# A change to a kernel

A Trainium2 kernel in raw Bass. Each change is traced through the code before it is run; then its result is given, and at the end why.

## The inputs

The reference program's inputs, by name, type and shape:

~~~text
x: float32 [32, 128, 128]
cond_1024: float32 [32, 128]
L0_cond_W_z: float32 [128, 128]
L0_cond_U_z: float32 [128, 128]
L0_cond_C_z: float32 [128, 128]
L0_cond_b_z: float32 [128]
L0_cond_W_r: float32 [128, 128]
L0_cond_U_r: float32 [128, 128]
L0_cond_C_r: float32 [128, 128]
L0_cond_b_r: float32 [128]
L0_cond_W: float32 [128, 128]
L0_cond_U: float32 [128, 128]
L0_cond_C: float32 [128, 128]
L0_cond_b: float32 [128]
L0_attn_W_in: float32 [128, 648]
L0_attn_conv_w: float32 [384, 16]
L0_attn_conv_b: float32 [384]
L0_attn_dt_bias: float32 [8]
L0_attn_A_log: float32 [8]
L0_attn_D: float32 [8]
L0_attn_init_states: float32 [8, 32, 64]
L0_attn_norm_w: float32 [256]
L0_attn_W_out: float32 [256, 128]
L0_attn_W_nl: float32 [128, 128]
L0_attn_b_nl: float32 [128]
L0_cond2_WQ_w: float32 [128, 1024]
L0_cond2_WQ_b: float32 [1024]
L0_cond2_WK_w: float32 [128, 1024]
L0_cond2_WK_b: float32 [1024]
L0_cond2_WV_w: float32 [128, 1024]
L0_cond2_WV_b: float32 [1024]
L0_cond2_WO_w: float32 [1024, 128]
L0_cond2_WO_b: float32 [128]
L0_ffn_router_kernel_DE: float32 [128, 8]
L0_ffn_kernel_gating_EDF: float32 [8, 128, 256]
L0_ffn_kernel_up_EDF: float32 [8, 128, 256]
L0_ffn_kernel_down_EFD: float32 [8, 256, 128]
L1_cond_Wx: float32 [128, 512]
L1_cond_Wh: float32 [128, 512]
L1_cond_b: float32 [512]
L1_attn_wq: float32 [128, 128]
L1_attn_bq: float32 [128]
L1_attn_wk: float32 [128, 128]
L1_attn_bk: float32 [128]
L1_attn_wv: float32 [128, 128]
L1_attn_bv: float32 [128]
L1_attn_wo: float32 [128, 128]
L1_attn_bo: float32 [128]
L1_attn_rel_bias: float32 [32, 16]
L1_cond2_Wx: float32 [128, 512]
L1_cond2_Wh: float32 [128, 512]
L1_cond2_b: float32 [512]
L1_ffn_sw1: float32 [128, 256]
L1_ffn_sw2: float32 [128, 256]
L1_ffn_sw3: float32 [256, 128]
L1_ffn_ew1: float32 [8, 128, 256]
L1_ffn_ew2: float32 [8, 128, 256]
L1_ffn_ew3: float32 [8, 256, 128]
L1_ffn_rw: float32 [128, 8]
L1_ffn_rb: float32 [8]
~~~

## The kernel

This version passes the check below. Parts that the changes do not touch are left out, as marked.

~~~python
import concourse.bass as bass
from concourse import mybir
from contextlib import ExitStack
from itertools import chain
import struct
F32 = mybir.dt.float32
F32R = mybir.dt.float32r
BF16 = mybir.dt.bfloat16
ALU = mybir.AluOpType
ACT = mybir.ActivationFunctionType
AX = mybir.AxisListType
NB, T, D = 32, 128, 128
class Signals:
    def __init__(self, nc, ctx):
        self.nc, self.ctx = nc, ctx
        self.sems, self.value, self.place = {}, {}, {}
        self.counting = True
    def sem(self, name):
        if name not in self.sems:
            self.sems[name] = self.ctx.enter_context(self.nc.semaphore("s_" + name))
        return self.sems[name]
    def inc(self, name, *key, by=1):
        self.value[name] = self.value.get(name, 0) + by
        if self.counting:
            self.place[(name, *key)] = self.value[name]
        return self.sem(name), by
    def dma(self, name, *key):
        return self.inc(name, *key, by=16)
    def at(self, name, *key):
        if self.counting:
            return self.sem(name), 1
        return self.sem(name), self.place[(name, *key)]
    def emit(self):
        self.counting, self.value = False, {}
class Tally:
    def matmul(self, *a, **k):
        return self
    transpose = activation = tensor_tensor = tensor_scalar = scalar_tensor_tensor = matmul
    tensor_copy = tensor_reduce = reciprocal = memset = affine_select = matmul
    dma_start = wait_ge = then_inc = nop = matmul
def weave(*lanes):
    lanes = [x if isinstance(x, tuple) else (x, 1) for x in lanes]
    while lanes:
        for lane in list(lanes):
            for _ in range(lane[1]):
                try:
                    next(lane[0])
                except StopIteration:
                    lanes.remove(lane)
                    break
def bc(ap, axis, n):
    a = ap.unsqueeze(axis)
    shape = list(a.shape)
    shape[axis] = n
    return a.broadcast_to(shape)
def mm(e, out, lhsT, rhs, start, stop):
    return e.matmul(out, lhsT, rhs, start=start, stop=stop, skip_group_check=True)
def mm3(e, out, a, b, start, stop):
    mm(e, out, a[0], b[0], start, False)
    mm(e, out, a[0], b[1], False, False)
    return mm(e, out, a[1], b[0], False, stop)
def mmh(e, out, o, w, h):
    for j in range(0, 128, 32):
        last = mm(e, out[j:j + 32, o:o + 32], w[:, j:j + 32], h, False, True)
    return last
def act(e, out, in_, func, bias=0.0, scale=1.0):
    return e.activation(out, in_, func, bias=bias, scale=scale)
def stt(e, out, a, s, b, op0, op1):
    return e.scalar_tensor_tensor(out=out, in0=a, scalar=s, in1=b, op0=op0, op1=op1)
def ts(e, out, a, s1, op0, s2=None, op1=None):
    if op1 is None:
        return e.tensor_scalar(out, a, s1, None, op0)
    return e.tensor_scalar(out, a, s1, s2, op0, op1)
def red(e, out, a, op):
    return e.tensor_reduce(out, a, axis=AX.X, op=op)
def sel(e, out, in_, op, fill, base, pattern, cm):
    return e.affine_select(out=out, in_=in_, compare_op=op, fill=fill, base=base, pattern=pattern, channel_multiplier=cm)
def col(v):
    return v.rearrange("(p o) -> p o", o=1)
def flat(t, un):
    return t[:, un[0]:un[0] + len(un), :].rearrange("p b t -> p (b t)")
UNITS = [list(range(i, i + 4)) for i in range(0, NB, 4)]
PAIRS = [list(range(i, i + 2)) for i in range(0, NB, 2)]
GATES = ("L0_cond_W_z", "L0_cond_W_r", "L0_cond_W", "L0_cond_U_z", "L0_cond_U_r", "L0_cond_U",
# ... lines 85 to 91 stand in the diff
A_LEAD, A_PROJ, A_VAL, A_TURN, A_OUT = 15, 31, 2, 5, 12
MIX_K, MIX_T = (0, 28), (24, 0)
ROUTE_TURN = 9
APREP_BEAT = 132
def program(nc, I, out):
    with ExitStack() as ctx:
        k = Kernel(nc, ctx, I, out)
        for engine in (k.tensor, k.scalar, k.vector, k.gpsimd, k.sync):
            engine(Tally())
        k.sig.emit()
        block = ctx.enter_context(nc.Block())
        block.tensor(k.tensor)
        block.scalar(k.scalar)
        block.vector(k.vector)
        block.gpsimd(k.gpsimd)
        block.sync(k.sync)
class Kernel:
    def __init__(self, nc, ctx, I, out):
        self.nc, self.ctx, self.I, self.out = nc, ctx, I, out
        self.sig = Signals(nc, ctx)
        self.at, self.inc, self.dma = self.sig.at, self.sig.inc, self.sig.dma
        sb = self.sb
        self.X = sb("X", [128, NB, T])
        self.G = sb("G", [128, NB, T])
        self.bank = [ctx.enter_context(nc.psum_tensor(f"B{i}", [128, 512], F32)) for i in range(8)]
        with nc.sbuf_tensor("spare", [128, 5120], F32) as self.spare:
            pass
        self.wr = [[sb(f"wr{i}{j}", [128, 768], F32R) for j in range(2)] for i in range(2)]
        self.gr = [[sb(f"gr{i}{j}", [128, 512], F32R) for j in range(2)] for i in range(2)]
        self.hr = [[sb(f"hr{i}{j}", [128, 512], F32R) for j in range(2)] for i in range(4)]
        with nc.sbuf_tensor("work", [128, 74 * 256], F32) as self.work:
            pass
        self.wres = sb("wres", [128, 14, 768], F32R)
        sb("worktail", [128, 74 * 256 - 14 * 768])
        self.catt = sb("catt", [128, 36 * 256])
        self.lay_constants()
        self.lay_gru()
        self.lay_mamba()
        self.lay_cond2()
        self.lay_moe()
        self.lay_lstm()
        self.lay_attn()
    def sb(self, name, shape, dt=F32):
        return self.ctx.enter_context(self.nc.sbuf_tensor(name, shape, dt))
    def area(self, base, shape, dt=F32):
        n = 1
        for s in shape[1:]:
            n *= s
        words = n if dt == F32 else (n + 1) // 2
        t, at = base
        assert at + words <= t.shape[1], (at, words, t.shape)
        base[1] = at + words
        v = t[0:shape[0], at:at + words]
        if dt != F32:
            v = v.bitcast(dt)
        if len(shape) == 3:
            v = v.rearrange("p (a b) -> p a b", b=shape[2])
        elif len(shape) == 4:
            v = v.rearrange("p (a b c) -> p a b c", b=shape[2], c=shape[3])
        return v
    def then(self, e, instruction, name, *key):
        instruction.then_inc(*self.inc(name, *key))
        e.wait_ge(*self.at(name, *key))
    def tensor(self, e):
        self.load_pe(e)
        weave(self.gru_pe(e), self.mprep_pe(e))
        weave((self.mdt_pe(e), 2), chain(self.mamba_pe(e, 0), self.cprep_pe(e)), self.mamba_pe(e, 1), self.conv_pe(e))
        weave(self.cond2_pe(e, 0), self.cond2_pe(e, 1))
        self.mix_pe(e, 0)
        self.attn_pe(e)
        self.mix_pe(e, 1)
    def scalar(self, e):
        self.load_act(e)
        weave(self.gru_act(e), self.mprep_act(e))
        weave((self.mdt_act(e), 2), chain(self.mamba_act(e, 0), self.cprep_act(e)), self.mamba_act(e, 1), self.conv_act(e))
        self.cprep_end_act(e)
        weave(self.cond2_act(e, 0), self.cond2_act(e, 1))
        self.mix_act(e, 0)
        self.attn_act(e)
        self.mix_act(e, 1)
# ... lines 172 to 212 left out
        at, inc, then = self.at, self.inc, self.then
# ... lines 214 to 222 left out
        inc, then = self.inc, self.then
# ... lines 224 to 256 left out
        at, inc = self.at, self.inc
# ... lines 258 to 269 left out
    def load_act(self, e):
        at, inc = self.at, self.inc
# ... lines 272 to 276 left out
        for u in range(0, 8, 2):
            e.wait_ge(*at("xt", u))
            act(e, flat(self.X, UNITS[u]), self.bank[2 + u % 4][:], ACT.Copy).then_inc(*inc("xin.act", u))
    def load_dve(self, e):
        at, inc = self.at, self.inc
        for u in range(1, 8, 2):
            e.wait_ge(*at("xt", u))
            e.tensor_copy(flat(self.X, UNITS[u]), self.bank[2 + u % 4][:]).then_inc(*inc("xin.dve", u))
# ... lines 285 to 307 left out
    def gru_inputs_pe(self, e, g, odd):
        at = self.at
        xq = self.X[:, :, 8 * g + odd:8 * g + 8:2]
# ... lines 311 to 319 left out
        at, inc, gw = self.at, self.inc, self.gw
# ... lines 321 to 329 left out
        for _ in self.gru_inputs_pe(e, 0, 0):
# ... lines 331 to 358 left out
        for _ in range(n):
# ... lines 360 to 368 left out
        at, inc, th = self.at, self.inc, self.gth
# ... lines 370 to 385 left out
    def gru_dve(self, e):
        at, inc, gw, gb, th = self.at, self.inc, self.gw, self.gb, self.gth
# ... lines 388 to 397 left out
        for t in range(T):
# ... lines 399 to 401 left out
            stt(e, self.grh[:], th[:, 1, :], 1.0, hp, ALU.add, ALU.mult).then_inc(*inc("gru.rh", t))
            e.wait_ge(*at("gru.tz", t))
            stt(e, self.gq[:], th[:, 0, :], -1.0, hp, ALU.add, ALU.mult).then_inc(*inc("gru.q", t))
            e.wait_ge(*at("gru.hh", t))
            stt(e, self.gzh[:], th[:, 0, :], 1.0, self.ghh[:], ALU.add, ALU.mult).then_inc(*inc("gru.k", t))
# ... lines 407 to 409 left out
            stt(e, hn, self.gq[:], -0.5, self.gzh[:], ALU.mult, ALU.add).then_inc(*inc("gru.h", t))
            yield
    def gru_pool(self, e):
        at, inc = self.at, self.inc
        rest = self.late_constants_pool(e)
        for t in range(T):
# ... lines 416 to 419 left out
            if t in (60, 64, 68):
                x = t - 60
                e.wait_ge(*at("mprep.dve", "id32"))
                e.tensor_tensor(self.tap[:, x * NT // 4:(x + 4) * NT // 4, :], bc(self.id32[:], 1, NT),
                                bc(self.cwp[:, x:x + 4, :].rearrange("p x m -> p (x m)"), 2, 32), ALU.mult).then_inc(
                    *inc("conv.tap"))
            yield
    def lay_mamba(self):
# ... lines 428 to 433 left out
        self.cw = sb("cw", [128, 3, 16])
# ... lines 435 to 441 left out
        self.cwp = sb("cwp", [128, 12, NT // 4])
        self.id32 = sb("id32", [128, 32])
        self.tap = self.area([self.work, 74 * 256 - 96 * NT], [128, 3 * NT, 32])
        w = [self.spare, 0]
        self.XR = [self.area(w, [128, 16, 127 + NT // 4]) for _ in range(2)]
        w = [self.work, 0]
        ar = lambda *s, dt=F32: self.area(w, list(s), dt)
        self.cvb = [ar(128, 3, 512) for _ in range(4)]
        self.c0b = [ar(128, 512) for _ in range(3)]
        self.XP = [ar(128, 4, 144) for _ in range(3)]
# ... lines 452 to 461 left out
    def mprep_load(self, e):
        I = self.I
        pairs = [(self.win[:], I["L0_attn_W_in"]),
# ... lines 465 to 467 left out
                 (self.cw[:], I["L0_attn_conv_w"].rearrange("(c p) k -> p c k", p=128)),
# ... lines 469 to 479 left out
        for g in range(4):
            pairs.append((self.cwp[32 * g:32 * g + 32, :, :], taps[:, :, NT // 4 * g:NT // 4 * (g + 1)]))
# ... lines 482 to 484 left out
        for _ in range(T - 6):
# ... lines 486 to 491 left out
        for _ in range(14):
# ... lines 493 to 495 left out
        for _ in range(T - 20):
# ... lines 497 to 499 left out
    def mprep_dve(self, e):
        at, inc = self.at, self.inc
        for _ in range(8):
# ... lines 503 to 508 left out
        e.wait_ge(*at("const", "ident"))
        for c in range(2):
            ts(e, self.dg[:, c, :], self.ident[:], self.dcol[:, c:c + 1], ALU.mult)
            yield
        red(e, self.id32[:], self.ident[:].rearrange("p (j m) -> p m j", j=4), ALU.add).then_inc(*inc("mprep.dve", "id32"))
        for _ in range(6):
            yield
        e.wait_ge(*at("mprep.act", "A"))
        ts(e, self.alog[:], self.alog[:], -1.0, ALU.mult).then_inc(*inc("mprep.dve", "A"))
    def mdt_pe(self, e):
        at, B = self.at, self.bank[0]
        e.wait_ge(*at("gru.g", T - 1))
        e.wait_ge(*at("mprep.dve", "A"))
        e.wait_ge(*at("mprep.act", "h0"))
        P = B[:, 0:256].rearrange("p (b h) -> p b h", h=8)
        for b in range(NB):
            last = mm(e, P[:, b, :], self.G[:, b, :], self.win[:, 640:648], True, True)
        last.then_inc(*self.inc("mdt.pe", "x"))
        for _ in range(12):
            yield
        e.wait_ge(*at("mdt.dve", "a"))
        e.wait_ge(*at("const", "tri"))
        P2 = B[:, 256:512].rearrange("p (b h) -> p b h", h=8)
        mm(e, P2, self.tri[:], self.adt, True, True).then_inc(*self.inc("mdt.pe", "c"))
    def mdt_act(self, e):
        at = self.at
        e.wait_ge(*at("mdt.dve", "e"))
        act(e, self.q1, self.q1, ACT.Exp).then_inc(*self.inc("mdt.act", "e"))
        for _ in range(12):
            yield
        e.wait_ge(*at("mdt.pe", "c"))
        P2 = self.bank[0][:, 256:512].rearrange("p (b h) -> p b h", h=8)
        act(e, self.ec, P2, ACT.Exp).then_inc(*self.inc("mdt.act", "c"))
    def mdt_dve(self, e):
        at, then = self.at, self.then
        P = self.bank[0][:, 0:256].rearrange("p (b h) -> p b h", h=8)
        x, ex, z, q, a = self.dth, self.q1, self.q2, self.q3, self.adt
        e.wait_ge(*at("mdt.pe", "x"))
        then(e, e.tensor_tensor(x, P, bc(self.dtb[:], 1, NB), ALU.add), "mdt.dve", "x")
        stt(e, ex, x, -1.0, x, ALU.mult, ALU.min).then_inc(*self.inc("mdt.dve", "e"))
        yield
        e.wait_ge(*at("mdt.act", "e"))
        then(e, ts(e, z, ex, 2.0, ALU.add), "mdt.dve", "z2")
        then(e, e.reciprocal(z, z), "mdt.dve", "zr")
        yield
        then(e, e.tensor_tensor(z, z, ex, ALU.mult), "mdt.dve", "z")
        then(e, e.tensor_tensor(ex, z, z, ALU.mult), "mdt.dve", "zz")
        then(e, ts(e, q, ex, 1 / 19, ALU.mult, 1 / 17, ALU.add), "mdt.dve", "q")
        for k in (15, 13, 11, 9, 7, 5, 3, 1):
            then(e, e.tensor_tensor(q, q, ex, ALU.mult), "mdt.dve", "qm", k)
            then(e, ts(e, q, q, 1.0 / k, ALU.add), "mdt.dve", "qa", k)
            yield
        e.tensor_tensor(q, q, z, ALU.mult)
        then(e, ts(e, x, x, 0.0, ALU.max, 0.5, ALU.mult), "mdt.dve", "xp")
        then(e, e.tensor_tensor(x, x, q, ALU.add), "mdt.dve", "dt")
        yield
        then(e, e.tensor_tensor(a, x, bc(self.alog[:], 1, NB), ALU.mult), "mdt.dve", "ah")
        ts(e, a, a, 2.0, ALU.mult).then_inc(*self.inc("mdt.dve", "a"))
        yield
    def conv_pe(self, e):
        at, inc = self.at, self.inc
        BI, BT = self.bank[6], self.bank[7]
        e.wait_ge(*at("gru.g", T - 1))
        e.wait_ge(*at("mprep.dve", "A"))
        e.wait_ge(*at("conv.tap"))
        def inputs(n):
            if n:
                e.wait_ge(*at("conv.x", n - 1))
            mm(e, BI[:], self.win[:, 256 + n % 3 * 128:384 + n % 3 * 128], flat(self.G, UNITS[n // 3]), True, True).then_inc(
                *inc("conv.in", n))
        inputs(0)
        yield
        for n in range(24):
            if n < 23:
                inputs(n + 1)
            yield
            e.wait_ge(*at(f"conv.r{n % 2}", n))
            if n:
                e.wait_ge(*at("conv.b", n - 1))
            for m in range(NT // 4):
                for j in range(4):
                    last = mm(e, BT[32 * j:32 * j + 32, :], self.tap[:, NT // 4 * (4 * (n % 3) + j) + m, :],
                              self.XR[n % 2][:, 4 * j:4 * j + 4, m:m + 128], m == 0, m == NT // 4 - 1)
                if m < NT // 4 - 1:
                    yield
            last.then_inc(*inc("conv.taps", n))
            yield
            if n % 3 == 2:
                yield
    def conv_act(self, e):
        at, inc = self.at, self.inc
        BI, BT = self.bank[6], self.bank[7]
        def taps_out(n):
            u, c = n // 3, n % 3
            e.wait_ge(*at("conv.taps", n))
            if u >= 4 and c == 0:
# ... lines 605 to 611 stand in the diff
        e.wait_ge(*at("conv.pad"))
# ... lines 613 to 619 stand in the diff
        inputs(0)
        yield
        n = 0
        for u in range(8):
            for c in range(3):
                if n:
                    taps_out(n - 1)
                if n >= 2:
                    tanh(n - 2)
                yield
                if n < 23:
                    inputs(n + 1)
                for _ in range(3):
                    yield
                n += 1
            yield
        taps_out(n - 1)
        tanh(n - 2)
        for _ in range(4):
            yield
        tanh(n - 1)
    def conv_dve(self, e):
        at, inc = self.at, self.inc
        def silu(n):
            u, c, th = n // 3, n % 3, self.cth[n % 2]
            cv, C0 = self.cvb[u % 4], self.c0b[u % 3]
            e.wait_ge(*at("conv.th", n))
            if c < 2:
                stt(e, cv[:, c, :], th, 1.0, cv[:, c, :], ALU.add, ALU.mult).then_inc(*inc("conv.silu", n))
            else:
                if u >= 3:
                    e.wait_ge(*at(f"mw{(u - 3) % 2}.pe", "y", (u - 3) // 2 * 4 + 3))
                stt(e, C0[0:64, :], th[64:128, :], 1.0, cv[64:128, c, :], ALU.add, ALU.mult).then_inc(*inc("conv.silu", "C"))
                stt(e, cv[0:64, c, :], th[0:64, :], 1.0, cv[0:64, c, :], ALU.add, ALU.mult).then_inc(*inc("conv.silu", n))
        for _ in range(5):
            yield
# ... lines 656 to 673 stand in the diff
        yield
    def conv_sp(self, e):
        for n in range(24):
            e.wait_ge(*self.at("conv.x", n))
            if n >= 2:
                e.wait_ge(*self.at("conv.taps", n - 2))
            else:
                e.wait_ge(*self.at("conv.pad"))
            for g in range(4):
                for j in range(4):
                    e.dma_start(self.XR[n % 2][32 * g:32 * g + 32, 4 * j:4 * j + 4, :],
                                self.XP[n % 3][32 * j:32 * j + 32, :, 1 + NT // 4 * g:128 + NT // 4 * (g + 1)]).then_inc(*self.dma(f"conv.r{n % 2}", n))
    def conv_pool(self, e):
        e.wait_ge(*self.at("xt", 7))
        for x in self.XP:
            e.memset(x[:, :, 0:16], 0.0).then_inc(*self.inc("conv.pad"))
        return
        yield
    def mamba_turns(self, wk, i):
        for _ in range(MAMBA_UNIT_TURNS[wk][i]):
            yield
    def mamba_pe(self, e, wk):
        at, inc = self.at, self.inc
        m, pe, dve, a = self.mw[wk], f"mw{wk}.pe", f"mw{wk}.dve", f"mw{wk}.act"
        B0, B1, B2 = self.bank[3 * wk:3 * wk + 3]
        def sums(n):
            ef = m["E"][n % 2].rearrange("p h t -> p (h t)")
            e.wait_ge(*at(a, "E", n))
            if n:
                e.wait_ge(*at(dve, "zz", n - 1))
            if n > 4 and n % 4 == 1:
                e.wait_ge(*at(dve, "X", n // 4 - 1))
            mm(e, B1[:], self.low[:], ef[:, 0:512], True, True).then_inc(*inc(pe, "lo", n, 0))
            if n:
                e.wait_ge(*at(dve, "xdt", n - 1))
            mm(e, B2[:], self.low[:], ef[:, 512:1024], True, True).then_inc(*inc(pe, "lo", n, 1))
        def gate(n):
            e.wait_ge(*at(a, "ex", n, 0))
            mm(e, B1[:, 0:256], self.G[:, UNITS[wk + 2 * (n // 4)][n % 4], :], self.win[:, 0:256], True, True).then_inc(
                *inc(pe, "z", n))
        def cross(n):
            u, t_ = wk + 2 * (n // 4), slice(n % 4 * 128, n % 4 * 128 + 128)
            cv, C0 = self.cvb[u % 4], self.c0b[u % 3]
            e.wait_ge(*at(a, "ex", n, 1))
            if n % 4 == 0 and n:
                e.wait_ge(*at(a, "yT", n // 4 - 1, 1))
            mm(e, B2[:, 256:384], cv[0:64, 2, t_], C0[0:64, t_], True, True)
            for c in range(2):
                last = e.transpose(B2[:, c * 128:c * 128 + 128], cv[:, c, t_], self.ident[:])
            last.then_inc(*inc(pe, "bc", n))
        for _ in range(MAMBA_DT_TURNS):
            yield
        e.wait_ge(*at("const", "low"))
        yield
        sums(0)
        yield
        yield
        gate(0)
        yield
        yield
        for i in range(4):
            u = wk + 2 * i
            cv, C0 = self.cvb[u % 4], self.c0b[u % 3]
            for _ in self.mamba_turns(wk, i):
                yield
            e.wait_ge(*at("conv.silu", 3 * u + 2))
            cross(4 * i)
            yield
            for j in range(4):
                n = 4 * i + j
                t_ = slice(j * 128, j * 128 + 128)
                yield
                if n < 15:
                    sums(n + 1)
                yield
                if j:
                    e.wait_ge(*at(dve, "y", n - 1))
                elif i:
                    e.wait_ge(*at(dve, "t", i - 1))
                for c in range(2):
# ... lines 754 to 796 left out
        at, inc = self.at, self.inc
# ... lines 798 to 824 left out
        for _ in range(MAMBA_DT_TURNS):
# ... lines 826 to 876 left out
    def mamba_dve(self, e, wk):
        at, inc, then = self.at, self.inc, self.then
        m, pe, me, a = self.mw[wk], f"mw{wk}.pe", f"mw{wk}.dve", f"mw{wk}.act"
        B0, B1, B2 = self.bank[3 * wk:3 * wk + 3]
        def gate(n):
            z = m["z"][n % 2]
            e.wait_ge(*at(a, "z", n))
            stt(e, z, z, 1.0, B1[:, 0:256], ALU.add, ALU.mult).then_inc(*inc(me, "zz", n))
        for _ in range(MAMBA_DT_TURNS + 4):
# ... lines 886 to 889 left out
        for i in range(4):
# ... lines 891 to 895 left out
            for j in range(4):
# ... lines 897 to 920 left out
                then(e, e.tensor_tensor(y, y, B0[:, 0:256], ALU.add), me, "y", n)
# ... lines 922 to 926 left out
            then(e, ts(e, m["ss"][:], m["ss"][:], 1 / 256, ALU.mult, 4e-5, ALU.add), me, "sm", i)
# ... lines 928 to 936 left out
            then(e, ts(e, m["tm"][:], m["tm"][:], 1.0, ALU.add), me, "t1", i)
# ... lines 938 to 944 left out
            stt(e, flat(self.X, ub), B1[:], self.bnl[:], flat(self.X, ub), ALU.add, ALU.add).then_inc(*inc(me, "X", i))
            yield
    def mamba_pool(self, e, wk):
        for i in range(4):
            ub = UNITS[wk + 2 * i]
            e.wait_ge(*self.at(f"mw{wk}.dve", "X", i))
            e.tensor_tensor(flat(self.X, ub), flat(self.X, ub), flat(self.G, ub), ALU.add).then_inc(
                *self.inc(f"mw{wk}.pool", "X", i))
# ... lines 953 to 990 left out
    def mamba_end(self, e):
        for wk in range(2):
            e.wait_ge(*self.at(f"mw{wk}.pool", "X", 3))
    def mamba_first_end(self, e):
        e.wait_ge(*self.at("mw0.pool", "X", 3))
        e.wait_ge(*self.at("conv.silu", 23))
# ... lines 997 to 1019 left out
        at, inc, bank = self.at, self.inc, self.bank
# ... lines 1021 to 1058 left out
        at, inc = self.at, self.inc
# ... lines 1060 to 1086 left out
    def cprep_dve(self, e):
        at, inc = self.at, self.inc
# ... lines 1089 to 1093 left out
        for i in range(2):
            r = slice(64 * i, 64 * i + 64)
            for d, o, b in ((self.akb, 0, self.ckc[:, 1, :]), (self.avb, 256, self.bv[:])):
                last = e.tensor_tensor(d[r, :, i, :], self.bank[0][r, o:o + 256].rearrange("p (c b) -> p c b", c=8),
                                       bc(b[r], 2, 32), ALU.add)
# ... lines 1099 to 1127 left out
    def cond2_pe(self, e, wk):
        at, inc = self.at, self.inc
# ... lines 1130 to 1132 left out
        for _ in range(COND2_LAG * wk):
# ... lines 1134 to 1138 left out
        for i in range(4):
# ... lines 1140 to 1158 left out
            for k, b in enumerate(un):
                mm(e, Bs[96:112, k * 128:k * 128 + 128], self.Gak[:, b, :], self.X[:, b, :], k == 0, True)
# ... lines 1161 to 1227 left out
    def cond2_act(self, e, wk):
        at, inc = self.at, self.inc
# ... lines 1230 to 1232 left out
        for _ in range(COND2_LAG * wk):
            yield
        e.wait_ge(*at(f"cd{wk}.pool"))
        def split(i):
            if i:
                e.wait_ge(*at(pe, "q", i - 1, 7))
            act(e, self.gr[wk][0][:], flat(self.X, UNITS[wk + 2 * i]), ACT.Copy).then_inc(*inc(a, "x", i))
# ... lines 1240 to 1283 left out
    def cond2_dve(self, e, wk):
        at, inc, then = self.at, self.inc, self.then
# ... lines 1286 to 1292 left out
        for _ in range(COND2_LAG * wk):
            yield
        def split(i):
            e.wait_ge(*at(a, "x", i))
            e.tensor_tensor(self.gr[wk][1][:], flat(self.X, UNITS[wk + 2 * i]), self.gr[wk][0][:].bitcast(F32),
                            ALU.subtract).then_inc(*inc(dve, "x", i))
        split(0)
        for i in range(4):
            un = UNITS[wk + 2 * i]
            def product(c, j):
# ... lines 1303 to 1310 left out
                stt(e, four(pr[n % 6]), four(Bq[:]), self.ckc[:, 0, c:c + 1], KP[:, c, :, j:j + 128], ALU.add,
# ... lines 1312 to 1326 left out
            then(e, e.tensor_tensor(S4[:, :, :, 3], S4[:, :, :, 3], self.cak[:, un[0]:un[0] + 4, :], ALU.add), dve, "s0", i)
# ... lines 1328 to 1331 left out
            then(e, red(e, m["sm"], sc, ALU.add), dve, "sum", i)
# ... lines 1333 to 1364 left out
    def cond2_pool(self, e, wk):
        at, inc = self.at, self.inc
# ... lines 1367 to 1375 left out
        for _ in range(COND2_LAG * wk):
            yield
        for i in range(4):
            for _ in range(30):
                yield
            for c in range(8):
# ... lines 1382 to 1392 left out
                e.tensor_tensor(av, u0, u1, ALU.add).then_inc(*inc(f"cd{wk}.pool", i, c))
                if c not in (3, 7):
                    e.wait_ge(*at(f"cd{wk}.pool", i, c))
                    e.wait_ge(*at(dve, "v", i, c, 2))
                    e.tensor_tensor(av, av, u2, ALU.add).then_inc(*inc(f"cd{wk}.pool", "att", i, c))
# ... lines 1398 to 1494 left out
        at, dma, E = self.at, self.dma, 8 + li
# ... lines 1496 to 1533 left out
        inc, lw = self.inc, self.lw
# ... lines 1535 to 1542 left out
        at, inc, then = self.at, self.inc, self.then
# ... lines 1544 to 1556 left out
    def lstm_inputs_pe(self, e, li, q):
        B, BO = self.lstm_banks(q)
        B3, B1 = (x.rearrange("p (s g b) -> p s g b", s=4, b=32) for x in (B[:, 0:384], BO[:, 0:128]))
        xq = self.X[:, :, 4 * q:4 * q + 4]
# ... lines 1561 to 1571 left out
        at, inc = self.at, self.inc
# ... lines 1573 to 1596 left out
        for _ in range(2):
# ... lines 1598 to 1607 left out
    def lstm_step_dve(self, e, li, t):
        at, inc, th, pq = self.at, self.inc, self.lth, self.lpq
# ... lines 1610 to 1612 left out
        self.then(e, stt(e, pq[:], th[:, 0:64], 1.0, th[:, 64:128], ALU.add, ALU.mult), "l.dve", "pq", li, t)
        stt(e, th[:, 96:128], pq[:, 32:64], 0.5, pq[:, 0:32], ALU.mult, ALU.add).then_inc(*inc("l.dve", "D", li, t))
# ... lines 1615 to 1617 left out
        stt(e, self.lh[:, t % 4, :], th[:, 128:160], 1.0, self.ltc[:], ALU.add, ALU.mult).then_inc(*inc("l.dve", "h", li, t))
# ... lines 1619 to 1659 left out
    def route_max_dve(self, e, li, u):
        at, inc, then = self.at, self.inc, self.then
# ... lines 1662 to 1666 left out
        if li:
            e.wait_ge(*at("ld.rb"))
            then(e, stt(e, pr, P, 0.5, bc(self.rb[:], 1, 4), ALU.mult, ALU.add), n, "pr", li, u)
# ... lines 1670 to 1673 left out
    def route_top_dve(self, e, li, u):
        at, inc, then = self.at, self.inc, self.then
# ... lines 1676 to 1678 left out
        if li == 0:
            e.wait_ge(*at("m.act", "ex", li, u))
            then(e, red(e, m1, pr, ALU.add), n, "sum", li, u)
# ... lines 1682 to 1689 left out
        for i, (m, f) in enumerate(((m1, f1), (m2, f2))):
# ... lines 1691 to 1700 left out
            if i == 0:
                then(e, stt(e, pr, f, -1e30 if li else -4.0, pr, ALU.mult, ALU.add), n, "rest", li, u)
# ... lines 1703 to 1705 left out
    def route_weight_dve(self, e, li, u):
        at, inc, then = self.at, self.inc, self.then
# ... lines 1708 to 1710 left out
        ts(e, m1, q1, -0.5, ALU.mult, 0.5, ALU.add)
        then(e, ts(e, m2, q1, 0.5, ALU.mult, 0.5, ALU.add), n, "w2", li, u)
# ... lines 1713 to 1716 left out
        e.tensor_tensor(f1, f1, f2, ALU.add).then_inc(*inc(n, "W", li, u))
# ... lines 1718 to 1741 left out
        at, inc, E = self.at, self.inc, 8 + li
# ... lines 1743 to 1798 left out
        for _ in prep:
            pass
    def silu_act(self, e, li, k):
        at = self.at
# ... lines 1803 to 1808 left out
        at, inc, E = self.at, self.inc, 8 + li
# ... lines 1810 to 1859 left out
        for _ in prep:
# ... lines 1861 to 1868 left out
    def mix_dve(self, e, li):
        at, inc, E = self.at, self.inc, 8 + li
# ... lines 1871 to 1884 left out
        for beat, k, t in self.beats(li):
# ... lines 1886 to 1893 left out
            if k is not None:
# ... lines 1895 to 1909 left out
                h = stt(e, self.hh[m], U, 0.5, src, ALU.mult, ALU.mult) if li else e.tensor_tensor(self.hh[m], U, src, ALU.mult)
# ... lines 1911 to 1916 left out
            if d % (2 * E) == 2 * E - 1 and 0 <= u < 8:
                Xu, O = self.chunk(self.X, u), self.tokens(BO[:])
# ... lines 1919 to 1921 left out
                e.tensor_tensor(self.tokens(self.ot) if li else Xu, Xu, O, ALU.add).then_inc(*inc("m.dve", "x", li, u))
# ... lines 1923 to 1939 left out
        for _ in prep:
            pass
    def mix_pool(self, e, li):
        at, inc = self.at, self.inc
# ... lines 1944 to 1953 left out
        for _ in fill:
# ... lines 1955 to 1997 left out
        at, inc, B = self.at, self.inc, self.bank[7]
# ... lines 1999 to 2018 left out
        at, inc, B = self.at, self.inc, self.bank[7]
# ... lines 2020 to 2031 left out
    def aprep_dve(self, e):
        at, inc, then, rel, relb = self.at, self.inc, self.then, self.rel, self.relb
# ... lines 2034 to 2046 left out
        e.tensor_tensor(self.ab[:, 3:4], self.ab[:, 3:4], self.bank[7][:, 0:1], ALU.add).then_inc(*inc("aprep.dve", "bo"))
# ... lines 2048 to 2057 left out
        at, inc, bank = self.at, self.inc, self.bank
# ... lines 2059 to 2130 left out
        at, inc = self.at, self.inc
# ... lines 2132 to 2171 left out
    def attn_dve(self, e):
        at, inc, then = self.at, self.inc, self.then
        B1, B2, BV, nm = self.bank[0:2], self.bank[2:4], self.bank[4:6], self.anm
        self.attn_begin(e)
        for s, n2, n1, pair in self.attn_slots():
            if n2 is not None:
# ... lines 2178 to 2181 left out
                e.tensor_tensor(self.aP[n2 % 4].rearrange("p h q -> p (h q)"), B2[n2 % 2][:],
                                self.bT[:, 4 * g:4 * g + 4, :].rearrange("p h q -> p (h q)"), ALU.add).then_inc(
# ... lines 2184 to 2202 left out
            if u is not None:
                Xu = flat(self.X, PAIRS[u])
                e.wait_ge(*at("at.pe", "wo", u))
                stt(e, Xu, BV[u % 2][:, 0:256], self.ab[:, 3:4], Xu, ALU.add, ALU.add).then_inc(*inc("at.dve", "x", u))
    def afill_pool(self, e):
        inc, then = self.inc, self.then
# ... lines 2209 to 2225 left out
        at, inc, then = self.at, self.inc, self.then
# ... lines 2227 to 2251 left out
        at, dma = self.at, self.dma
# ... lines 2253 to 2317 left out
~~~

## The check

Each version is built for the chip and then run in the instruction-level simulator with its race detector on. The run must end, and the outputs must be finite and agree with the reference within bounds. A version can fail by a data race, a semaphore race, a deadlock, NaN or inf, wrong values, a read of memory that it has not written, or a refusal by the build. The simulator fills memory that was never written with NaN and refuses most reads of bytes that still belong to an earlier tile.

## Change 1, to the kernel above

~~~diff
--- before.py
+++ after.py
@@ -85,7 +85,7 @@
          "L0_cond_C_z", "L0_cond_C_r", "L0_cond_C")
 EXPERTS = (("L0_ffn_kernel_gating_EDF", "L0_ffn_kernel_up_EDF", "L0_ffn_kernel_down_EFD"),
            ("L1_ffn_ew1", "L1_ffn_ew2", "L1_ffn_ew3"))
-NT = 12
+NT = 16
 COND2_LAG = 22
 MAMBA_DT_TURNS = 6
 MAMBA_UNIT_TURNS = ((8, 1, 1, 1), (22, 1, 1, 1))
@@ -605,7 +605,7 @@
                 e.wait_ge(*at(f"mw{u % 2}.pe", "y", (u - 4) // 2 * 4 + 3))
             act(e, self.cvb[u % 4][:, c, :], BT[:], ACT.Identity, bias=self.cb[:, c:c + 1]).then_inc(*inc("conv.b", n))
         def tanh(n):
-            e.wait_ge(*at("conv.acc", n))
+            e.wait_ge(*at("conv.b", n))
             if n >= 2:
                 e.wait_ge(*at("conv.silu", n - 2))
             act(e, self.cth[n % 2], self.cvb[n // 3 % 4][:, n % 3, :], ACT.Tanh, scale=0.5).then_inc(*inc("conv.th", n))
@@ -613,7 +613,6 @@
         def inputs(n):
             e.wait_ge(*at("conv.in", n))
             if n >= 3:
-                e.wait_ge(*at("conv.acc", n - 3))
                 e.wait_ge(*at(f"conv.r{(n - 3) % 2}", n - 3))
             act(e, self.XP[n % 3][:, :, 16:144], BI[:].rearrange("p (b t) -> p b t", b=4), ACT.Copy).then_inc(
                 *inc("conv.x", n))
@@ -656,18 +655,11 @@
         n = 0
         for u in range(8):
             for c in range(3):
-                X, acc = self.XP[n % 3], self.cvb[u % 4][:, c, :].rearrange("p (b t) -> p b t", b=4)
                 yield
                 if n:
                     silu(n - 1)
-                e.wait_ge(*at("conv.b", n))
-                for k in range(NT, 16):
-                    if k > NT:
-                        e.wait_ge(*at("conv.acc", n, k - 1))
-                    stt(e, acc, X[:, :, 1 + k:129 + k], self.cw[:, c, k:k + 1], acc, ALU.mult, ALU.add).then_inc(
-                        *(inc("conv.acc", n, k) if k < 15 else inc("conv.acc", n)))
-                    if k < 15:
-                        yield
+                for _ in range(3):
+                    yield
                 n += 1
             yield
         silu(n - 1)
~~~

### Trace

1. The diff by hunk.
 - `NT` 12→16: `cwp` [128,12,4], `tap` [128,48,32] at word 74*256-96*NT of `work`, `XR` rows of 131, the `gru_pool` tap build, the `m` loop and yields of `conv_pe`, the DMA slices of `conv_sp`.
 - `tanh` (ACT) waits on `conv.b` n in place of `conv.acc` n; touches `cvb`, `cth`.
 - `inputs` (ACT) drops the wait on `conv.acc` n-3 before it writes `XP[n%3]`.
 - `conv_dve` drops the `stt` accumulations, the wait on `conv.b` n and every `conv.acc` increment; three bare yields replace them.

2. Are the new sizes in bounds? `XR`: 2 × 16 × 131 = 4192 words of the 5120 in `spare`. `tap`: 48 × 32 = 1536 = 96*16 words, from 17408 to 18944, exactly the end. The printed mamba areas are `cvb` 6144, `c0b` 1536 and `XP` 1728 words, 9408 in all. Lines 452-461 are left out, so whether others cross 17408 cannot be told. `cwp` grows by 48 bytes per partition.

3. Do the taps still name the right data? `gru_pool` at t=60, 64, 68 has x=0, 4, 8 and writes `tap` rows 0:16, 16:32, 32:48, each with 4×4 = 16 columns of `cwp`. `conv_pe` reads row 4*(4*(n%3)+j)+m; its last is 4*11+3 = 47. `conv_sp` copies `XP` columns 1+4g : 132+4g, 131 wide; for g=3 that is 13:144, the end of `XP`. Partition group g at shift m reads column 1+4g+m+t, which is tap k=4g+m. The removed `stt` for k read `1 + k:129 + k`, the same columns. All 16 taps are covered once, and the arithmetic is complete.

4. Does a removed wait open a race? `XP[n%3]` is now read only by the DMAs of `conv_sp`. ACT's `inputs(n)` waits for the full `conv.r` count of n-3: 16 DMAs × 16 = 256 per chunk. DMA n+2 on the same semaphore is issued only after `conv.taps` n, and that matmul followed PE's wait for the full count of n, so later DMAs cannot fill the count early. For `XP`, that wait suffices.

5. `cvb`: ACT writes it in `taps_out(n)` with `conv.b`, and `tanh(n)` waits for that. DVE's `silu(n)` waits for `conv.th` n, which is issued behind that wait, so the DVE read is ordered after the write without its own `conv.b` wait. `BT` in bank 7 is rewritten after `conv.b` n-1, and `BI` in bank 6 after `conv.x` n-1. `cth[n%2]` is guarded by `conv.silu` n-2. No operand kind is new, and no printed line still names `conv.acc`.

6. Does the issue order still work? `weave` fixes each engine's order by counting yields, and each engine stops at its first unmet wait. Per chunk, `conv_pe` formerly yielded 1 + 2 + 1 = 4 times, plus one per unit: 13 rounds. With NT=16, `if m < NT//4 - 1: yield` yields three times, so a chunk is 5 rounds and a unit 16. `conv_act` remains at 1 + 3 per chunk, 13 per unit. `conv_dve` remains at 1 + 3 as well, 13 per unit. Only PE is stretched.

7. Rounds by hand. On PE, `inputs(0)` is round 1, chunk 0 is rounds 2-6, chunk 1 is 7-11, chunk 2 is 12-16, and one empty yield follows at 17. So `conv.taps` 3u+2 is issued in round 16+16u, formerly 13+13u. For u=7: 128 against 104. On ACT, `taps_out(n-1)` is issued in round 2+13u+4c of chunk n=3u+c; `taps_out(22)` is in round 101. PE issues `conv.taps` 22 in round 2+112+5+4 = 123. Formerly it was 2+91+4+3 = 100, just ahead of ACT's 101.

8. Does the first use survive? In `mamba_pe` for wk=0, the lead is 6+1+1+1+1+1 = 11 yields, then 8 turns, so `cross(0)`, behind `e.wait_ge(*at("conv.silu", 3 * u + 2))`, is in round 20. `conv.taps` 2 is in 16, which is early enough. For wk=1 the turns are 22, so the wait for silu 5 is in round 34, and `conv.taps` 5 is in 32. That holds too, though the slack fell from 8 rounds to 2.

9. What of later units? Let L be the yields of one mamba unit; part of it (lines 754-796) is left out. The wait for unit 2 is in round 20+L, for unit 6 in 20+3L, for unit 7 in 34+3L. The `mamba_pe` lane runs before `conv_pe` in a round, so strict order is needed: 48 < 20+L, 112 < 20+3L, 128 < 34+3L. The last asks L ≥ 32. Two streams serve eight conv units at 13 rounds, which suggests L near 26; then unit 2 waits in round 46 for `conv.taps` 8 of round 48.

10. Can L be 32 or more? ACT's `taps_out(21)`, in round 2+91+4 = 97, waits for `mw1.pe` y 7, the last block of wk=1's second unit, which ends near round 34+2L. The ACT work feeding that y must stand before round 97, so L can hardly exceed about 31. This is an estimate, since the ACT lane's yields are left out, but it falls short of 32.

11. Is there a second cycle that does not use L? ACT stops at `taps_out(22)` in round 101 until PE's round 123. Between those, PE's mamba lanes still have work: with L ≥ 26, wk=1 runs past round 34+3*26 = 112. Their `sums(n)` waits for `at(a, "E", n)` and `cross` for `ex`. If the ACT lane issues these at about the same round as PE, they stand behind `taps_out(22)`: ACT waits for a later PE matmul, PE for a later ACT instruction. The lag starts small (`taps_out(2)` in ACT round 15, PE round 16) and grows by three rounds a unit to 22, so the cycle can close well before the end. The Trainium skill says ACT and DVE are strict FIFO and matmuls stay in program order, so no engine steps around the blocked wait.

12. Weighing: tap indices, sizes and removed waits close. The unprinted `work` areas are a lesser doubt, as is a use of words 17408-17792. The round counts of PE against ACT and of `conv.taps` against `cross` predict a cycle of waits, on any timing, since the order is static. The forecast is a deadlock in the mamba and conv phase.

Verdict before the run: it deadlocks (chance of passing: 12 in 100).

### Result

The version deadlocked.

~~~text
DeadlockException: Deadlock detected!
simulate(): machine quiescent with 17 timeline(s) still parked — deadlock:
  core 0 I-20027: parked on SemWait { wait: SyncWait { sync_type: semaphore, id: 131, ant_name: Some("s_conv.taps"), wait_mode: sem_ge_imm, wait_value: Some(4), wait_reg: None }, receive_overhead_ns: 8 }
  core 0 I-26560: parked on SemWait { wait: SyncWait { sync_type: semaphore, id: 183, ant_name: Some("s_conv.th"), wait_mode: sem_ge_imm, wait_value: Some(3), wait_reg: None }, receive_overhead_ns: 7 }
  core 0 I-34101: parked on SemWait { wait: SyncWait { sync_type: semaphore, id: 140, ant_name: Some("s_mw0.dve"), wait_mode: sem_ge_imm, wait_value: Some(39), wait_reg: None }, receive_overhead_ns: 35 }
[cut]
~~~

## Trying a fix

The message's `conv.taps` count of 4 is `taps_out(3)` on ACT; `conv.th` 3 is DVE's `silu(2)`. The third line, `s_mw0.dve` 39, likely only follows; the rest is cut. Step 8 compared `cross(0)` with `conv.taps` 2, but `conv.silu` 2 needs `tanh(2)`, which ACT issues behind `taps_out(3)` in round 19. With `NT = 16` the yield in `conv_pe`'s `m` loop runs three times per chunk, so PE issues `conv.taps` 3 in round 22, behind `cross(0)` of round 20. PE waits for DVE, DVE for ACT, ACT for PE. With `NT` 12 it stood in round 18. A repair must restore four PE rounds per chunk; `conv_act` and `conv_dve` still keep four. Later mamba turns alone would leave PE's three-round drift per unit.

~~~diff
--- before.py
+++ after.py
@@ -590,5 +590,5 @@
                     last = mm(e, BT[32 * j:32 * j + 32, :], self.tap[:, NT // 4 * (4 * (n % 3) + j) + m, :],
                               self.XR[n % 2][:, 4 * j:4 * j + 4, m:m + 128], m == 0, m == NT // 4 - 1)
-                if m < NT // 4 - 1:
+                if m < NT // 4 - 2:
                     yield
             last.then_inc(*inc("conv.taps", n))
~~~

The last two shifts of a chunk now share a round, so a chunk is again four rounds and a unit 13: `conv.taps` 3 is in round 18 and `conv.taps` 22 in round 100, ahead of ACT's 19 and 101. All lanes regain the passing order, with fewer waits. No semaphore count changes. What remains is `tap` at words 17408-17792 of `work`, where a left-out area could overlap; that weighs little. Chance of passing: 86 in 100.

The patched version passed the check.

The run confirms the pacing diagnosis: with two yields per chunk in the `m` loop, the version passes with `NT = 16` and the waits still dropped; it was not run on a chip. PE's own parked line is cut from the message, so PE's place at `cross(0)` follows from the round count. The patch cures the fault. It gives up the chance for other lanes to issue between the last two shifts. Dropping the yield after `inputs(n + 1)` in `conv_pe` instead would also give four rounds; that was not run. The try's "must restore four PE rounds per chunk" is too strict: matching rounds in `conv_act`, `conv_dve` and the mamba lanes could also keep each wait behind what it needs, which was not run either.

## Why change 1 failed

The deciding rule comes from the code: an engine's static issue order must not put a wait ahead of an instruction that the wait needs, directly or through another engine's queue. Before the change, two yields in the `m` loop kept PE's taps ahead of the `conv.silu` wait before `cross`. The Trainium skill's PSUM page gives strict FIFO for ScalarE and VectorE, and its tensor engine page keeps matmuls in program order, so a chip would hang too (not run).

The trace in hindsight. The forecast was right, but the cycle was placed too late. Steps 6 and 7 decided it: only PE is stretched.

Step 8 is false: "`conv.taps` 2 is in 16, which is early enough" stops one chunk short. Its "That holds too" fails as well: silu 5 needs `conv.taps` 6, round 38, after 34.

Step 9's "48 < 20+L, 112 < 20+3L" used the wrong chunks: `conv.taps` 9 and 21 stand in rounds 54 and 118. Its L near 26, step 10's bound and step 11's ACT rounds for `E` and `ex` rested on left-out lines or an estimate; none was needed.

The patched version keeps `NT = 16` and the dropped waits, which settles the doubt about `work` and agrees with step 4 on `XP`, for the simulator.

To carry over. When a change alters the yields of one lane of statically woven engine programs, recount for each cross-engine wait the issue round of every instruction it needs, including those queued ahead of the producer on its own engine, as `taps_out(3)` is ahead of `tanh(2)`. None of them may stand behind that wait on the waiting engine.
